# Reworked handling of the last two sequences: their residual rows held in the transpose staging buffers, and a shorter normalisation tail for the final one

A Trainium2 kernel in raw Bass, reviewed for correctness before it was run.

## The reference

~~~python
import numpy as np
import jax
import jax.numpy as jnp
def _softmax(x, axis=-1):
    return jax.nn.softmax(x, axis=axis)
def _gelu(x):
    return jax.nn.gelu(x, approximate=True)
def _silu(x):
    return jax.nn.silu(x)
def _sigmoid(x):
    return jax.nn.sigmoid(x)
def _layernorm(x, axis=-1, eps=1e-05):
    m = jnp.mean(x, axis=axis, keepdims=True)
    v = jnp.var(x, axis=axis, keepdims=True)
    return (x - m) / jnp.sqrt(v + eps)
def _scatter_add(tgt, idx, src, axis=0):
    return tgt.at[idx].add(src)
def _segment_sum(src, seg, n):
    return jax.ops.segment_sum(src, seg, n)
kernel_name = 'mk_cond_seq_d1_seqx_r2_f2cc4d'
def setup_inputs(seed: int=0):
    np.random.seed(seed)
    _w = jnp.asarray
    def _rec_inputs():
        import jax
        import jax.numpy as jnp
        _rk = jax.random.key(seed)
        x = -1.528e-05 + 0.9999 * jax.random.normal(jax.random.fold_in(_rk, 1), (128, 128, 1024), jnp.float32)
        _lenS = 128 - jax.random.randint(jax.random.fold_in(_rk, 7), (128,), 0, max(1, 128 // 4) + 1, jnp.int32)
        _lenS2 = 128 - jax.random.randint(jax.random.fold_in(_rk, 8), (128,), 0, max(1, 128 // 4) + 1, jnp.int32)
        itok_B_1_2 = jax.random.randint(jax.random.fold_in(_rk, 11), (128,), 1, 3, jnp.int32)
        return (x, itok_B_1_2)
    x, itok_B_1_2 = _rec_inputs()
    def _L0_cond_setup():
        import jax, jax.numpy as jnp
        import numpy as np
        H = 1024
        K = 512
        R = 3
        B = 8
        S = 1024
        LN_EPS = 1e-05
        key = jax.random.key(seed)
        ks = jax.random.split(key, 8)
        sd_d = 1.0 / np.sqrt(H)
        sd_u = 1.0 / np.sqrt(K)
        return {'role': jax.random.randint(ks[0], (B,), 0, R), 'hidden_states': jax.random.normal(ks[1], (B, S, H), dtype=jnp.float32), 'W_down': jax.random.uniform(ks[2], (R, H, K), jnp.float32, -sd_d, sd_d), 'b_down': jax.random.uniform(ks[3], (R, K), jnp.float32, -sd_d, sd_d), 'W_up': jax.random.uniform(ks[4], (R, K, H), jnp.float32, -sd_u, sd_u), 'b_up': jax.random.uniform(ks[5], (R, H), jnp.float32, -sd_u, sd_u), 'gamma': jnp.ones((R, H), jnp.float32), 'beta': jnp.zeros((R, H), jnp.float32)}
    _L0_cond_all = _L0_cond_setup()
    _L0_cond_in = {k: v for k, v in _L0_cond_all.items() if k in ('W_down', 'b_down', 'W_up', 'b_up', 'gamma', 'beta')}
    del _L0_cond_all
    return {'x': x, 'itok_B_1_2': itok_B_1_2, 'L0_cond_W_down': _L0_cond_in['W_down'], 'L0_cond_b_down': _L0_cond_in['b_down'], 'L0_cond_W_up': _L0_cond_in['W_up'], 'L0_cond_b_up': _L0_cond_in['b_up'], 'L0_cond_gamma': _L0_cond_in['gamma'], 'L0_cond_beta': _L0_cond_in['beta']}
def reference(x, itok_B_1_2, L0_cond_W_down, L0_cond_b_down, L0_cond_W_up, L0_cond_b_up, L0_cond_gamma, L0_cond_beta):
    import jax
    import jax.numpy as jnp
    def _L0_cond_ref(role, hidden_states, W_down, b_down, W_up, b_up, gamma, beta):
        import jax, jax.numpy as jnp
        import numpy as np
        H = 1024
        K = 512
        R = 3
        B = 8
        S = 1024
        LN_EPS = 1e-05
        h = jnp.einsum('bsh,bhk->bsk', hidden_states, W_down[role]) + b_down[role][:, None, :]
        h = jax.nn.gelu(h, approximate=False)
        u = jnp.einsum('bsk,bkh->bsh', h, W_up[role]) + b_up[role][:, None, :]
        y = hidden_states + u
        mean = jnp.mean(y, axis=-1, keepdims=True)
        var = jnp.mean(jnp.square(y - mean), axis=-1, keepdims=True)
        yn = (y - mean) * jax.lax.rsqrt(var + LN_EPS)
        return yn * gamma[role][:, None, :] + beta[role][:, None, :]
    x = _L0_cond_ref(itok_B_1_2, x, L0_cond_W_down, L0_cond_b_down, L0_cond_W_up, L0_cond_b_up, L0_cond_gamma, L0_cond_beta)
    return x
_drawn_inputs = setup_inputs
def setup_inputs(seed=0):
    import zlib
    import numpy as np
    out = dict(_drawn_inputs(seed))
    spreads = {'L0_cond_gamma': (1.0, 0.2), 'L0_cond_beta': (0.0, 0.1)}
    factors = {'L0_cond_b_down': 8.0}
    for name, (base, spread) in spreads.items():
        noise = np.random.default_rng([zlib.crc32(name.encode()), seed]).standard_normal(out[name].shape)
        drawn = base * np.exp(spread * noise) if base else spread * noise
        out[name] = jnp.asarray(drawn.astype(out[name].dtype))
    for name, factor in factors.items():
        out[name] = (out[name] * factor).astype(out[name].dtype)
    return out
~~~

## The kernel before

This version passed the check below.

~~~python
from contextlib import ExitStack
import concourse.bass as bass
from concourse import mybir
F32 = mybir.dt.float32
F32R = mybir.dt.float32r
I32 = mybir.dt.int32
ALU = mybir.AluOpType
ACT = mybir.ActivationFunctionType
P = 128
BLK = 32
NQ = P // BLK
LN_EPS = 1e-05
NEWTON = 3
RSQRT_SEED = 0x5F3759DF - (1 << 22) - (1 << 30)
def adapter_kernel(nc, x, role, W_down, b_down, W_up, b_up, gamma, beta, out):
    B, T, H = x.shape
    R, _, K = W_down.shape
    FC, PC = H, H // 2
    assert T == P and B <= P and B % 4 == 0 and B >= 16 and R == 3
    HC = H // P
    KC = K // P
    QH = H // NQ
    QK = K // NQ
    NH = H // 512
    DN = HC * K // PC
    UN = KC * H // PC
    FD = HC * K // FC
    FU = KC * H // FC
    EARLY = FD // 2
    LATE = FD + FU // 2
    HEAD = 8
    RING = 4
    with ExitStack() as ctx:
        def sb(name, shape, dt=F32):
            return ctx.enter_context(nc.sbuf_tensor(name, shape, dt))
        def psum(name, cols):
            return ctx.enter_context(nc.psum_tensor(name, [P, cols], F32))
        def sem(name):
            return ctx.enter_context(nc.semaphore(name))
        wd_hi = sb("wd_hi", [P, 2 * HC * K], F32R)
        wd_lo = sb("wd_lo", [P, 2 * HC * K], F32R)
        wu_hi = sb("wu_hi", [P, 2 * KC * H], F32R)
        wu_lo = sb("wu_lo", [P, 2 * KC * H], F32R)
        BD, BU, GAMMA, BETA, PARAMS = 0, K, K + H, K + 2 * H, K + 3 * H
        params = sb("params", [P, 2 * PARAMS])
        x_quad = [sb(f"x_quad{i}", [P, NQ, QH]) for i in range(2)]
        xT_raw = sb("xT_raw", [P, HC, T])
        xT_hi = sb("xT_hi", [P, HC, T], F32R)
        xT_lo = sb("xT_lo", [P, HC, T], F32R)
        h = sb("h", [P, K])
        h_dram = nc.dram_tensor("h_dram", [P, K], F32, kind="Internal").ap()
        h_quad = sb("h_quad", [P, NQ, QK])
        hT_hi = sb("hT_hi", [P, KC, T], F32R)
        hT_lo = sb("hT_lo", [P, KC, T], F32R)
        row = [sb(f"row{i}", [P, H]) for i in range(RING)]
        w_raw = [sb(f"w_raw{i}", [P, PC]) for i in range(2)]
        ysum = sb("ysum", [P, 2])
        neg_mean = sb("neg_mean", [P, 2])
        sqsum = sb("sqsum", [P, 2])
        neg_half_var = sb("neg_half_var", [P, 2])
        rstd = [sb(f"rstd{n}", [P, 2]) for n in range(NEWTON + 1)]
        rstd_sq = sb("rstd_sq", [P, 2])
        factor = sb("factor", [P, 2])
        last_sum = sb("last_sum", [P, NH])
        NUMBER, WEIGHTS_AT, PARAMS_AT, WHEN_SPLIT, WHEN_LOADED, ROWS = range(6)
        table = sb("table", [1, ROWS * B + 1], I32)
        role_col = sb("role_col", [P, 1], I32)
        iota_col = sb("iota_col", [P, 1], I32)
        rank = sb("rank", [P, 1])
        key_col = sb("key_col", [P, 1])
        n_first_col = sb("n_first_col", [P, 1])
        opener = sb("opener", [P, 3])
        step_col = sb("step_col", [P, 1])
        slot_col = sb("slot_col", [P, 1])
        order_cols = sb("order_cols", [P, ROWS])
        scratch = x_quad[1][:, :, :].rearrange("p g f -> p (g f)")
        role_row, iota_row, key_row, cmp_row, onehot = (scratch[:, n * P:n * P + B] for n in range(5))
        role_row, iota_row = role_row.bitcast(I32), iota_row.bitcast(I32)
        p_down = psum("p_down", K)
        p_hT = psum("p_hT", KC * T)
        p_up = [psum(f"p_up{i}", H) for i in range(2)]
        p_sq = psum("p_sq", H)
        roles_loaded, iotas_ready = sem("roles_loaded"), sem("iotas_ready")
        sort_step, order_ready = sem("sort_step"), sem("order_ready")
        order_in_psum, table_ready = sem("order_in_psum"), sem("table_ready")
        first_raw = [sem(f"first_raw{i}") for i in range(RING)]
        first_hi, first_split = sem("first_hi"), sem("first_split")
        pool_raw = [sem(f"pool_raw{i}") for i in range(2)]
        pool_hi, pieces_split = sem("pool_hi"), sem("pieces_split")
        bias_loaded, params_loaded, slot_free = sem("bias_loaded"), sem("params_loaded"), sem("slot_free")
        quad_loaded = [sem(f"quad_loaded{i}") for i in range(2)]
        row_loaded = [sem(f"row_loaded{i}") for i in range(RING)]
        stored = [sem(f"stored{i}") for i in range(RING)]
        x_transposed, x_hi_ready, x_lo_ready = sem("x_transposed"), sem("x_hi_ready"), sem("x_lo_ready")
        down_done, biased, gelu_done = sem("down_done"), sem("biased"), sem("gelu_done")
        h_stored, h_quad_loaded = sem("h_stored"), sem("h_quad_loaded")
        h_transposed, h_hi_ready, h_lo_ready = sem("h_transposed"), sem("h_hi_ready"), sem("h_lo_ready")
        up_done, x_plus_bias, y_ready, mean_ready = sem("up_done"), sem("x_plus_bias"), sem("y_ready"), sem("mean_ready")
        squared, scaled, out_ready = sem("squared"), sem("scaled"), sem("out_ready")
        last_half_up, last_step, last_out = sem("last_half_up"), sem("last_step"), sem("last_out")
        half_var_ready = sem("half_var_ready")
        rstd_ready = [sem(f"rstd_ready{n}") for n in range(NEWTON + 1)]
        square_ready = [sem(f"square_ready{n}") for n in range(NEWTON)]
        factor_ready = [sem(f"factor_ready{n}") for n in range(NEWTON)]
        def seq(i, k, d):
            return i + k + d, 8 * i + 16 * ((k + d) // 2), (k + d) % 2
        def turn(i, k, d):
            return 4 * i + 16 * ((k + d) // RING), (k + d) % RING
        def live(b):
            return not isinstance(b, int) or 0 <= b < B
        def late(b, least):
            return not isinstance(b, int) or b >= least
        def is_last(b):
            return isinstance(b, int) and b == B - 1
        def is_step(i, k, n):
            return isinstance(i, int) and i + k == n
        def turned(i, k):
            b = i + k - 2
            return b + 1 if isinstance(b, int) and b >= B - 2 else b
        def split_h(b):
            if isinstance(b, int) and b >= B - 2:
                c = (b - B + 2) * KC
                return xT_hi[:, c:c + KC, :], xT_lo[:, c:c + KC, :]
            return hT_hi[:, :, :], hT_lo[:, :, :]
        def flat(t):
            return t.rearrange("p c t -> p (c t)")
        def pipeline(eng, body, first, last):
            for i in range(first, HEAD):
                body(i - i % RING, i % RING)
            with eng.Fori(HEAD, B - RING, RING) as i:
                for k in range(RING):
                    body(i, k)
            for i in range(B - RING, last + 1):
                body(i - i % RING, i % RING)
        def look_up(eng, line, b, least, most):
            at = line * B + b
            src = table[0:1, at:at + 1] if isinstance(b, int) else table[0:1, bass.ds(at, 1)]
            return eng.value_load(src, min_val=least, max_val=most)
        def cols(t, start, size):
            return t[:, start:start + size] if isinstance(start, int) else t[:, bass.ds(start, size)]
        wd_view = W_down.rearrange("r (q c a) k -> r q a c k", q=NQ, a=BLK)
        wu_view = W_up.rearrange("r (q c a) h -> r q a c h", q=NQ, a=BLK)
        h_view = h_dram.rearrange("(g t) (q f) -> q t g f", g=NQ, q=NQ)
        x_view = x.rearrange("b (g t) (q f) -> b q t g f", g=NQ, q=NQ)
        block = ctx.enter_context(nc.Block())
        @block.sync
        def _(sp):
            sp.dma_start(role_row[0:B, :], role.partition_broadcast(B)).then_inc(roles_loaded, 16)
            sp.dma_start(role_col[0:B, :], role.rearrange("(b o) -> b o", o=1)).then_inc(roles_loaded, 16)
            def load_first(n):
                buf = row[n % RING]
                if n >= RING:
                    sp.wait_ge(first_split, n - RING + 1)
                for q in range(NQ):
                    if n < FD:
                        w = FC // K
                        dst = buf[BLK * q:BLK * q + BLK, 0:FC].rearrange("p (c k) -> p c k", c=w)
                        sp.dma_start(dst, wd_view[R - 1, q, :, n * w:n * w + w, :]).then_inc(first_raw[n % RING], 16)
                    else:
                        sp.dma_start(buf[BLK * q:BLK * q + BLK, 0:FC], wu_view[R - 1, q, :, n - FD, :]).then_inc(
                            first_raw[n % RING], 16)
            for n in range(EARLY):
                load_first(n)
            sp.wait_ge(table_ready, 1)
            def load_row(b, ring16, ring):
                n = look_up(sp, NUMBER, b, 0, B - 1)
                if late(b, RING):
                    sp.wait_ge(stored[ring], ring16)
                else:
                    sp.wait_ge(first_split, FD + FU - RING + ring + 1)
                sp.dma_start(row[ring][:, :], x[bass.ds(n, 1), :, :].rearrange("o t h -> (o t) h")).then_inc(
                    row_loaded[ring], 16)
            def body(i, k):
                b, _, par = seq(i, k, 2)
                if live(b):
                    n = look_up(sp, NUMBER, b, 0, B - 1)
                    if late(b, 2):
                        sp.wait_ge(x_transposed, b - 1)
                    elif b == 1:
                        sp.wait_ge(table_ready, 2)
                    for q in range(NQ):
                        src = x_view[bass.ds(n, 1), q].rearrange("o t g f -> (o t) g f")
                        sp.dma_start(x_quad[par][BLK * q:BLK * q + BLK, :, :], src).then_inc(quad_loaded[par], 16)
                if isinstance(i, int) and i + k < 0:
                    for n in (range(EARLY, LATE), range(LATE, FD + FU))[i + k + 2]:
                        load_first(n)
                b, _, _ = seq(i, k, -1)
                if live(b):
                    sp.wait_ge(h_stored, 16 * b + 16)
                    if late(b, 1):
                        sp.wait_ge(h_transposed, b)
                    for q in range(NQ):
                        sp.dma_start(h_quad[BLK * q:BLK * q + BLK, :, :], h_view[q]).then_inc(h_quad_loaded, 16)
                b, _, _ = seq(i, k, -4)
                if live(b):
                    ring = turn(i, k, -4)[1]
                    n = look_up(sp, NUMBER, b, 0, B - 1)
                    if is_last(b):
                        for half in range(NH):
                            at = slice(half * 512, half * 512 + 512)
                            sp.wait_ge(last_out, half + 1)
                            sp.dma_start(out[bass.ds(n, 1), :, at].rearrange("o t h -> (o t) h"),
                                         row[ring][:, at]).then_inc(stored[ring], 16)
                    else:
                        sp.wait_ge(out_ready, b + 2)
                        sp.dma_start(out[bass.ds(n, 1), :, :].rearrange("o t h -> (o t) h"), row[ring][:, :]).then_inc(
                            stored[ring], 16)
                b, _, _ = seq(i, k, -1)
                if live(b) and not is_last(b):
                    load_row(b, *turn(i, k, -1))
                b, _, _ = seq(i, k, 0)
                if live(b):
                    if late(b, 1):
                        sp.wait_ge(h_quad_loaded, 16 * NQ * b)
                    sp.wait_ge(gelu_done, b + 1)
                    sp.dma_start(h_dram[:, :], h[:, :]).then_inc(h_stored, 16)
                if is_last(b):
                    load_row(b, 16 * (b // RING), b % RING)
            body(-2, 0)
            pipeline(sp, body, -1, B + 3)
            for ring in range(RING):
                sp.wait_ge(stored[ring], 16 * (B // RING) + (16 * (NH - 1) if ring == (B - 1) % RING else 0))
        @block.gpsimd
        def _(pool):
            pool.iota(iota_row[0:B, :], [[1, B]], base=0, channel_multiplier=0).then_inc(iotas_ready, 1)
            pool.iota(iota_col[:, :], [[0, 1]], base=0, channel_multiplier=1).then_inc(iotas_ready, 1)
            pool.memset(opener[:, 0:2], 0.0).then_inc(pieces_split, 1)
            def load_bias(step):
                at = step % 2 * PARAMS + BD
                pool.dma_start(params[:, at:at + K], b_down[R - 1 - step].partition_broadcast(P)).then_inc(bias_loaded, 16)
            def load_params(step):
                for at, src in ((BU, b_up), (GAMMA, gamma), (BETA, beta)):
                    at += step % 2 * PARAMS
                    pool.dma_start(params[:, at:at + H], src[R - 1 - step].partition_broadcast(P)).then_inc(params_loaded, 16)
            load_bias(0)
            pool.wait_ge(first_split, FD)
            load_params(0)
            pool.wait_ge(first_split, FD + FU)
            pool.wait_ge(table_ready, 2)
            n_first = pool.value_load(table[0:1, ROWS * B:ROWS * B + 1], min_val=0, max_val=B)
            def split_piece(par, raw_count, count, hi, lo, start):
                pool.wait_ge(pool_raw[par], raw_count)
                pool.tensor_copy(cols(hi, start, PC), w_raw[par][:, :]).then_inc(pool_hi, 1)
                pool.wait_ge(pool_hi, count)
                pool.tensor_tensor(cols(lo, start, PC), w_raw[par][:, :], cols(hi, start, PC).bitcast(F32),
                                   ALU.subtract).then_inc(pieces_split, 1)
            for step in range(1, R):
                r, slot = R - 1 - step, step % 2
                pool.wait_ge(bias_loaded, 16 * step)
                pool.wait_ge(params_loaded, 48 * step)
                if step == 2:
                    pool.wait_ge(first_split, FD + FU)
                    pool.wait_ge(up_done, n_first + 1)
                    pool.wait_ge(out_ready, n_first + 1)
                    pool.tensor_tensor(opener[:, 0:1], opener[:, 0:1], opener[:, 1:2], ALU.add).then_inc(slot_free, 1)
                    pool.wait_ge(slot_free, 1)
                load_bias(step)
                load_params(step)
                raw0 = (step - 1) * (DN // 2 + UN // 2) * 64
                done = (step - 1) * (DN + UN)
                with pool.Fori(0, DN // 2) as m:
                    for par in range(2):
                        for q in range(NQ):
                            src = wd_view[r, q, :, bass.ds(2 * m + par, 1), :].rearrange("a c k -> a (c k)")
                            pool.dma_start(w_raw[par][BLK * q:BLK * q + BLK, :], src).then_inc(pool_raw[par], 16)
                    for par in range(2):
                        split_piece(par, raw0 + 64 * m + 64, done + 2 * m + par + 1, wd_hi, wd_lo,
                                    slot * HC * K + 2 * PC * m + PC * par)
                    pool.wait_ge(pieces_split, done + 2 * m + 3)
                raw0 += DN // 2 * 64
                done += DN
                with pool.Fori(0, UN // 2) as m:
                    for par in range(2):
                        for q in range(NQ):
                            src = wu_view[r, q, :, bass.ds(m, 1), PC * par:PC * par + PC].rearrange("a c h -> a (c h)")
                            pool.dma_start(w_raw[par][BLK * q:BLK * q + BLK, :], src).then_inc(pool_raw[par], 16)
                    for par in range(2):
                        split_piece(par, raw0 + 64 * m + 64, done + 2 * m + par + 1, wu_hi, wu_lo,
                                    slot * KC * H + 2 * PC * m + PC * par)
                    pool.wait_ge(pieces_split, done + 2 * m + 3)
        def first_piece(n):
            buf = row[n % RING][:, 0:FC]
            count = 16 * NQ * (n // RING + 1)
            if n < FD:
                return buf, wd_hi[:, n * FC:n * FC + FC], wd_lo[:, n * FC:n * FC + FC], count
            m = n - FD
            return buf, wu_hi[:, m * FC:m * FC + FC], wu_lo[:, m * FC:m * FC + FC], count
        @block.scalar
        def _(act):
            act.wait_ge(pieces_split, 1)
            act.activation(factor[:, 0:1], opener[:, 0:1], ACT.Gelu)
            def round_first(n):
                buf, hi, lo, count = first_piece(n)
                act.wait_ge(first_raw[n % RING], count)
                act.activation(hi, buf, ACT.Copy).then_inc(first_hi, 1)
            for n in range(EARLY):
                round_first(n)
            act.wait_ge(x_transposed, 1)
            act.activation(xT_hi[:, :, :], xT_raw[:, :, :], ACT.Copy).then_inc(x_hi_ready, 1)
            for n in range(EARLY, LATE):
                round_first(n)
            def round_h(b):
                act.wait_ge(h_transposed, b + 1)
                if isinstance(b, int) and b >= B - 2:
                    act.wait_ge(down_done, B)
                elif late(b, 1):
                    act.wait_ge(up_done, b + 1)
                act.activation(flat(split_h(b)[0]), p_hT[:, :], ACT.Copy).then_inc(h_hi_ready, 1)
            def body(i, k):
                b = turned(i, k)
                if live(b):
                    round_h(b)
                b, _, par = seq(i, k, -3)
                if live(b):
                    act.wait_ge(mean_ready, b + 1)
                    act.activation(p_sq[:, :], row[turn(i, k, -3)[1]][:, :], ACT.Square, bias=neg_mean[:, par:par + 1],
                                   accum_out=sqsum[:, par:par + 1]).then_inc(squared, 1)
                b, _, par = seq(i, k, 1)
                if live(b):
                    act.wait_ge(x_transposed, b + 1)
                    act.wait_ge(down_done, b)
                    act.activation(xT_hi[:, :, :], xT_raw[:, :, :], ACT.Copy).then_inc(x_hi_ready, 1)
                b, _, par = seq(i, k, 0)
                if live(b):
                    act.wait_ge(biased, b + 1)
                    act.activation(h[:, :], h[:, :], ACT.Gelu).then_inc(gelu_done, 1)
                if is_step(i, k, B - 1):
                    round_h(B - 2)
                if isinstance(i, int) and i + k == 0:
                    for n in range(LATE, FD + FU):
                        round_first(n)
                b, _, par = seq(i, k, -3)
                if live(b):
                    one = slice(par, par + 1)
                    v = neg_half_var[:, one]
                    act.wait_ge(squared, b + 1)
                    act.activation(v, sqsum[:, one], ACT.Copy, scale=-0.5 / H, bias=-0.5 * LN_EPS).then_inc(half_var_ready, 1)
                    act.wait_ge(half_var_ready, b + 1)
                    act.activation(rstd[0][:, one].bitcast(I32), v.bitcast(I32), ACT.Copy, scale=-0.5,
                                   bias=float(RSQRT_SEED)).then_inc(rstd_ready[0], 1)
                    for n in range(NEWTON):
                        r = rstd[n][:, one]
                        act.wait_ge(rstd_ready[n], b + 1)
                        act.activation(rstd_sq[:, one], r, ACT.Square).then_inc(square_ready[n], 1)
                        act.wait_ge(square_ready[n], b + 1)
                        act.activation(factor[:, one], rstd_sq[:, one], ACT.Copy, scale=v, bias=1.5).then_inc(factor_ready[n], 1)
                        act.wait_ge(factor_ready[n], b + 1)
                        act.activation(rstd[n + 1][:, one], r, ACT.Copy, scale=factor[:, one]).then_inc(rstd_ready[n + 1], 1)
            pipeline(act, body, 0, B + 2)
        @block.vector
        def _(dve):
            steps = [0]
            def chain(*group):
                for ins in group:
                    ins.then_inc(sort_step, 1)
                steps[0] += len(group)
                dve.wait_ge(sort_step, steps[0])
            dve.wait_ge(roles_loaded, 32)
            dve.wait_ge(iotas_ready, 2)
            chain(dve.tensor_scalar(key_row[0:B, :], role_row[0:B, :], 0, R - 1, ALU.max, ALU.min),
                  dve.tensor_scalar(key_col[0:B, :], role_col[0:B, :], 0, R - 1, ALU.max, ALU.min))
            chain(dve.tensor_scalar(cmp_row[0:B, :], key_row[0:B, :], float(R - 1), None, ALU.is_equal, ALU.add,
                                    accum_out=n_first_col[0:B, :]),
                  dve.tensor_scalar(step_col[0:B, :], key_col[0:B, :], -1.0, float(R - 1), ALU.mult, ALU.add))
            chain(dve.scalar_tensor_tensor(key_row[0:B, :], key_row[0:B, :], -float(B), iota_row[0:B, :], ALU.mult, ALU.add),
                  dve.scalar_tensor_tensor(key_col[0:B, :], key_col[0:B, :], -float(B), iota_col[0:B, :], ALU.mult, ALU.add),
                  dve.tensor_scalar(slot_col[0:B, :], step_col[0:B, :], -1.0, 2.0, ALU.mult, ALU.add))
            chain(dve.tensor_scalar(cmp_row[0:B, :], key_row[0:B, :], key_col[0:B, :], None, ALU.is_lt, ALU.add,
                                    accum_out=rank[0:B, :]),
                  dve.tensor_tensor(slot_col[0:B, :], step_col[0:B, :], slot_col[0:B, :], ALU.mult))
            dve.tensor_copy(order_cols[0:B, NUMBER:NUMBER + 1], iota_col[0:B, :])
            for line, col, scale, offset in ((WEIGHTS_AT, slot_col, HC * K, 0), (PARAMS_AT, slot_col, PARAMS, 0),
                                            (WHEN_SPLIT, step_col, DN + UN, 1), (WHEN_LOADED, step_col, 16, 16)):
                dve.tensor_scalar(order_cols[0:B, line:line + 1], col[0:B, :], float(scale), float(offset), ALU.mult, ALU.add)
            dve.tensor_scalar(onehot[0:B, :], iota_row[0:B, :], rank[0:B, :], None, ALU.is_equal).then_inc(order_ready, 1)
            chain(dve.tensor_copy(table[0:1, ROWS * B:ROWS * B + 1], n_first_col[0:1, :]))
            dve.wait_ge(order_in_psum, 1)
            dve.tensor_copy(table[0:1, 0:B], p_up[1][0:1, 0:B]).then_inc(table_ready, 1)
            dve.wait_ge(order_in_psum, 2)
            dve.tensor_copy(table[0:1, B:ROWS * B], p_up[0][0:1, 0:(ROWS - 1) * B]).then_inc(table_ready, 1)
            dve.memset(opener[:, 2:3], 0.0).then_inc(out_ready, 1)
            def split_first(n):
                buf, hi, lo, _ = first_piece(n)
                dve.wait_ge(first_hi, n + 1)
                dve.tensor_tensor(lo, buf, hi.bitcast(F32), ALU.subtract).then_inc(first_split, 1)
            def transpose_x(i, k):
                b, half16, par = seq(i, k, 0)
                dve.wait_ge(quad_loaded[par], NQ * half16 + 16 * NQ)
                if late(b, 1):
                    dve.wait_ge(x_lo_ready, b)
                dve.transpose(xT_raw[:, :, :].rearrange("p c (g t) -> p g c t", g=NQ),
                              x_quad[par][:, :, :].rearrange("p g (c a) -> p g c a", a=BLK)).then_inc(x_transposed, 1)
            def split_x(b):
                dve.wait_ge(x_hi_ready, b + 1)
                dve.tensor_tensor(xT_lo[:, :, :], xT_raw[:, :, :], xT_hi[:, :, :].bitcast(F32),
                                  ALU.subtract).then_inc(x_lo_ready, 1)
            for n in range(EARLY):
                split_first(n)
            transpose_x(0, 0)
            split_x(0)
            for n in range(EARLY, LATE):
                split_first(n)
            def transpose_h(b):
                dve.wait_ge(h_quad_loaded, 16 * NQ * b + 16 * NQ)
                if late(b, 1):
                    dve.wait_ge(h_lo_ready, b)
                dve.transpose(p_hT[:, :].rearrange("p (c g t) -> p g c t", c=KC, g=NQ),
                              h_quad[:, :, :].rearrange("p g (c a) -> p g c a", a=BLK)).then_inc(h_transposed, 1)
            def subtract_h(b):
                hi, lo = split_h(b)
                dve.wait_ge(h_hi_ready, b + 1)
                dve.tensor_tensor(flat(lo), p_hT[:, :], flat(hi).bitcast(F32), ALU.subtract).then_inc(h_lo_ready, 1)
            def add_bias(b, ring16, ring, at):
                dve.wait_ge(row_loaded[ring], ring16 + 16)
                dve.tensor_tensor(row[ring][:, :], row[ring][:, :], cols(params, at + BU, H),
                                  ALU.add).then_inc(x_plus_bias, 1)
            def body(i, k):
                at = {}
                for d in (-4, -3, -2, 0):
                    b = seq(i, k, d)[0]
                    if live(b):
                        at[d] = look_up(dve, PARAMS_AT, b, 0, PARAMS)
                b = seq(i, k, 0)[0]
                if live(b):
                    when_loaded = look_up(dve, WHEN_LOADED, b, 16, 16 * R)
                b, _, par = seq(i, k, -3)
                if live(b):
                    y = row[turn(i, k, -3)[1]]
                    dve.wait_ge(up_done, b + 2)
                    dve.wait_ge(x_plus_bias, b + 1)
                    dve.scalar_tensor_tensor(y[:, :], p_up[par][:, :], 1.0, y[:, :], ALU.mult, ALU.add,
                                             accum_out=ysum[:, par:par + 1]).then_inc(y_ready, 1)
                    dve.wait_ge(y_ready, b + 1)
                    dve.tensor_scalar(neg_mean[:, par:par + 1], ysum[:, par:par + 1], -1.0 / H, None,
                                      ALU.mult).then_inc(mean_ready, 1)
                b = turned(i, k)
                if live(b):
                    transpose_h(b)
                b, _, par = seq(i, k, -4)
                if live(b):
                    y = row[turn(i, k, -4)[1]]
                    dve.wait_ge(scaled, b + 1)
                    dve.wait_ge(rstd_ready[NEWTON], b + 1)
                    dve.scalar_tensor_tensor(y[:, :], y[:, :], rstd[NEWTON][:, par:par + 1],
                                             cols(params, at[-4] + BETA, H), ALU.mult, ALU.add).then_inc(out_ready, 1)
                b = turned(i, k)
                if live(b):
                    subtract_h(b)
                if live(seq(i, k, 1)[0]):
                    transpose_x(i, k + 1)
                b = seq(i, k, 0)[0]
                if live(b):
                    dve.wait_ge(bias_loaded, when_loaded)
                    if late(b, 1):
                        dve.wait_ge(params_loaded, 3 * when_loaded)
                        dve.wait_ge(h_stored, 16 * b)
                    dve.wait_ge(down_done, b + 1)
                    dve.tensor_tensor(h[:, :], p_down[:, :], cols(params, at[0] + BD, K), ALU.add).then_inc(biased, 1)
                if is_step(i, k, B - 1):
                    transpose_h(B - 2)
                b = seq(i, k, -2)[0]
                if live(b) and not (isinstance(b, int) and b >= B - 2):
                    if not late(b, 1):
                        dve.wait_ge(params_loaded, 3 * look_up(dve, WHEN_LOADED, b, 16, 16 * R))
                    add_bias(b, *turn(i, k, -2), at[-2])
                if is_step(i, k, B - 1):
                    subtract_h(B - 2)
                if live(seq(i, k, 1)[0]):
                    split_x(seq(i, k, 1)[0])
                if isinstance(i, int) and i + k == 0:
                    for n in range(LATE, FD + FU):
                        split_first(n)
                b, _, par = seq(i, k, -3)
                if live(b):
                    y = row[turn(i, k, -3)[1]]
                    dve.wait_ge(squared, b + 1)
                    dve.scalar_tensor_tensor(y[:, :], y[:, :], neg_mean[:, par:par + 1],
                                             cols(params, at[-3] + GAMMA, H), ALU.add, ALU.mult).then_inc(scaled, 1)
                if is_step(i, k, B - 1) or is_step(i, k, B):
                    b = turned(i, k) + (1 if is_step(i, k, B - 1) else 0)
                    add_bias(b, 16 * (b // RING), b % RING, look_up(dve, PARAMS_AT, b, 0, PARAMS))
            pipeline(dve, body, 0, B + 1)
            b, par, ring = B - 1, (B - 1) % 2, (B - 1) % RING
            at_before, at_last = (look_up(dve, PARAMS_AT, n, 0, PARAMS) for n in (b - 1, b))
            y = row[ring]
            dve.wait_ge(x_plus_bias, b + 1)
            dve.wait_ge(last_half_up, 1)
            dve.scalar_tensor_tensor(y[:, 0:512], p_up[par][:, 0:512], 1.0, y[:, 0:512], ALU.mult, ALU.add,
                                     accum_out=last_sum[:, 0:1]).then_inc(last_step, 1)
            dve.wait_ge(up_done, b + 2)
            dve.scalar_tensor_tensor(y[:, 512:H], p_up[par][:, 512:H], 1.0, y[:, 512:H], ALU.mult, ALU.add,
                                     accum_out=last_sum[:, 1:2]).then_inc(last_step, 1)
            dve.wait_ge(last_step, 2)
            dve.tensor_scalar(neg_mean[:, par:par + 1], last_sum[:, 0:1], last_sum[:, 1:2], -1.0 / H, ALU.add,
                              ALU.mult).then_inc(mean_ready, 1)
            before = row[(b - 1) % RING]
            dve.wait_ge(scaled, b)
            dve.wait_ge(rstd_ready[NEWTON], b)
            dve.scalar_tensor_tensor(before[:, :], before[:, :], rstd[NEWTON][:, 1 - par:2 - par],
                                     cols(params, at_before + BETA, H), ALU.mult, ALU.add).then_inc(out_ready, 1)
            dve.wait_ge(squared, b + 1)
            dve.scalar_tensor_tensor(y[:, :], y[:, :], neg_mean[:, par:par + 1], cols(params, at_last + GAMMA, H),
                                     ALU.add, ALU.mult).then_inc(scaled, 1)
            dve.wait_ge(scaled, b + 1)
            dve.wait_ge(rstd_ready[NEWTON], b + 1)
            for half in range(NH):
                part = y[:, half * 512:half * 512 + 512]
                dve.scalar_tensor_tensor(part, part, rstd[NEWTON][:, par:par + 1], cols(params, at_last + BETA + half * 512, 512),
                                         ALU.mult, ALU.add).then_inc(last_out, 1)
        @block.tensor
        def _(pe):
            pe.wait_ge(order_ready, 1)
            pe.matmul(p_up[1][0:1, 0:B], order_cols[0:B, NUMBER:NUMBER + 1], onehot[0:B, :], start=True,
                      stop=True).then_inc(order_in_psum, 1)
            for n in range(ROWS - 1):
                mm = pe.matmul(p_up[0][0:1, n * B:n * B + B], order_cols[0:B, n + 1:n + 2], onehot[0:B, :], start=True, stop=True)
                if n == 0:
                    mm.then_inc(up_done, 1)
            mm.then_inc(order_in_psum, 1)
            pe.wait_ge(table_ready, 2)
            def product(dst, a_hi, a_lo, w_hi, w_lo, first, last):
                pe.matmul(dst, a_hi, w_hi, start=first, stop=False)
                pe.matmul(dst, a_hi, w_lo, start=False, stop=False)
                return pe.matmul(dst, a_lo, w_hi, start=False, stop=last)
            def body(i, k):
                at = {}
                for d in (-2, 0):
                    b = seq(i, k, d)[0]
                    if live(b):
                        at[d] = look_up(pe, WEIGHTS_AT, b, 0, HC * K)
                b = seq(i, k, 0)[0]
                if live(b):
                    when_split = look_up(pe, WHEN_SPLIT, b, 1, (R - 1) * (DN + UN) + 1)
                b, _, _ = seq(i, k, 0)
                if live(b):
                    pe.wait_ge(pieces_split, when_split)
                    pe.wait_ge(x_lo_ready, b + 1)
                    for c in range(HC):
                        if isinstance(b, int) and b == 0 and c % (FC // K) == 0:
                            pe.wait_ge(first_split, c // (FC // K) + 1)
                        mm = product(p_down[:, :], xT_hi[:, c, :], xT_lo[:, c, :], cols(wd_hi, at[0] + c * K, K),
                                     cols(wd_lo, at[0] + c * K, K), c == 0, c == HC - 1)
                    mm.then_inc(down_done, 1)
                b, _, par = seq(i, k, -2)
                if live(b):
                    if isinstance(b, int) and b == 0:
                        pe.wait_ge(first_split, FD + FU)
                    pe.wait_ge(h_lo_ready, b + 1)
                    if late(b, 2):
                        pe.wait_ge(y_ready, b - 1)
                    hi, lo = split_h(b)
                    for n in range(NH):
                        for c in range(KC):
                            off = at[-2] + c * H + n * 512
                            mm = product(p_up[par][:, n * 512:n * 512 + 512], hi[:, c, :], lo[:, c, :],
                                         cols(wu_hi, off, 512), cols(wu_lo, off, 512), c == 0, c == KC - 1)
                        if is_last(b) and n == 0:
                            mm.then_inc(last_half_up, 1)
                    mm.then_inc(up_done, 1)
            pipeline(pe, body, 0, B + 1)
_INS = ["x", "itok_B_1_2", "L0_cond_W_down", "L0_cond_b_down", "L0_cond_W_up", "L0_cond_b_up", "L0_cond_gamma", "L0_cond_beta"]
def kernel(**inputs):
    import numpy as _np
    import concourse.bacc as _bacc
    from concourse import mybir as _mybir
    from concourse.bass_utils import run_bass_kernel_spmd as _run
    nc = _bacc.Bacc("TRN2", target_bir_lowering=False, num_devices=1)
    arrays, args = {}, []
    for name in _INS:
        a = _np.ascontiguousarray(inputs[name])
        arrays[f"in_{name}"] = a
        args.append(nc.dram_tensor(f"in_{name}", a.shape, _mybir.dt.from_np(a.dtype), kind="ExternalInput").ap())
    out = nc.dram_tensor("out", inputs["x"].shape, _mybir.dt.float32, kind="ExternalOutput").ap()
    adapter_kernel(nc, *args, out)
    return _run(nc, [arrays], core_ids=[0]).results[0]["out"]
~~~

## The change

The change shortens the end of the pipeline. Once the last two sequences are transposed, their `x_quad` buffers are free, so the plain rows of x for those sequences are loaded there instead of waiting for a slot in the `row` ring, and their bias adds move earlier. For the very last sequence, the ScalarE Newton chain gives way to one `Sqrt`, whose table is loaded ahead by a dummy call. A VectorE reciprocal and one Newton step follow, and scale is now split into halves, as finish already was, so that the first store can leave sooner.

~~~diff
--- before.py
+++ after.py
@@ -61,8 +61,9 @@
         rstd = [sb(f"rstd{n}", [P, 2]) for n in range(NEWTON + 1)]
         rstd_sq = sb("rstd_sq", [P, 2])
         factor = sb("factor", [P, 2])
         last_sum = sb("last_sum", [P, NH])
+        last_std, last_seed, last_factor, last_rstd = (sb(f"last_{n}", [P, 1]) for n in ("std", "seed", "factor", "rstd"))
         NUMBER, WEIGHTS_AT, PARAMS_AT, WHEN_SPLIT, WHEN_LOADED, ROWS = range(6)
         table = sb("table", [1, ROWS * B + 1], I32)
         role_col = sb("role_col", [P, 1], I32)
         iota_col = sb("iota_col", [P, 1], I32)
@@ -97,8 +98,9 @@
         h_transposed, h_hi_ready, h_lo_ready = sem("h_transposed"), sem("h_hi_ready"), sem("h_lo_ready")
         up_done, x_plus_bias, y_ready, mean_ready = sem("up_done"), sem("x_plus_bias"), sem("y_ready"), sem("mean_ready")
         squared, scaled, out_ready = sem("squared"), sem("scaled"), sem("out_ready")
         last_half_up, last_step, last_out = sem("last_half_up"), sem("last_step"), sem("last_out")
+        last_std_ready = sem("last_std_ready")
         half_var_ready = sem("half_var_ready")
         rstd_ready = [sem(f"rstd_ready{n}") for n in range(NEWTON + 1)]
         square_ready = [sem(f"square_ready{n}") for n in range(NEWTON)]
         factor_ready = [sem(f"factor_ready{n}") for n in range(NEWTON)]
@@ -111,8 +113,12 @@
         def late(b, least):
             return not isinstance(b, int) or b >= least
         def is_last(b):
             return isinstance(b, int) and b == B - 1
+        def row_of(b, ring):
+            if isinstance(b, int) and b >= B - 2:
+                return x_quad[b % 2][:, :, :].rearrange("p g f -> p (g f)")
+            return row[ring][:, :]
         def is_step(i, k, n):
             return isinstance(i, int) and i + k == n
         def turned(i, k):
             b = i + k - 2
@@ -180,8 +186,13 @@
                         sp.wait_ge(table_ready, 2)
                     for q in range(NQ):
                         src = x_view[bass.ds(n, 1), q].rearrange("o t g f -> (o t) g f")
                         sp.dma_start(x_quad[par][BLK * q:BLK * q + BLK, :, :], src).then_inc(quad_loaded[par], 16)
+                elif b >= B:
+                    n = look_up(sp, NUMBER, b - 2, 0, B - 1)
+                    sp.wait_ge(x_transposed, b - 1)
+                    sp.dma_start(row_of(b - 2, 0), x[bass.ds(n, 1), :, :].rearrange("o t h -> (o t) h")).then_inc(
+                        quad_loaded[par], 16)
                 if isinstance(i, int) and i + k < 0:
                     for n in (range(EARLY, LATE), range(LATE, FD + FU))[i + k + 2]:
                         load_first(n)
                 b, _, _ = seq(i, k, -1)
@@ -199,24 +210,22 @@
                         for half in range(NH):
                             at = slice(half * 512, half * 512 + 512)
                             sp.wait_ge(last_out, half + 1)
                             sp.dma_start(out[bass.ds(n, 1), :, at].rearrange("o t h -> (o t) h"),
-                                         row[ring][:, at]).then_inc(stored[ring], 16)
+                                         row_of(b, ring)[:, at]).then_inc(stored[ring], 16)
                     else:
                         sp.wait_ge(out_ready, b + 2)
-                        sp.dma_start(out[bass.ds(n, 1), :, :].rearrange("o t h -> (o t) h"), row[ring][:, :]).then_inc(
+                        sp.dma_start(out[bass.ds(n, 1), :, :].rearrange("o t h -> (o t) h"), row_of(b, ring)).then_inc(
                             stored[ring], 16)
                 b, _, _ = seq(i, k, -1)
-                if live(b) and not is_last(b):
+                if live(b) and not (isinstance(b, int) and b >= B - 2):
                     load_row(b, *turn(i, k, -1))
                 b, _, _ = seq(i, k, 0)
                 if live(b):
                     if late(b, 1):
                         sp.wait_ge(h_quad_loaded, 16 * NQ * b)
                     sp.wait_ge(gelu_done, b + 1)
                     sp.dma_start(h_dram[:, :], h[:, :]).then_inc(h_stored, 16)
-                if is_last(b):
-                    load_row(b, 16 * (b // RING), b % RING)
             body(-2, 0)
             pipeline(sp, body, -1, B + 3)
             for ring in range(RING):
                 sp.wait_ge(stored[ring], 16 * (B // RING) + (16 * (NH - 1) if ring == (B - 1) % RING else 0))
@@ -312,9 +321,9 @@
                     round_h(b)
                 b, _, par = seq(i, k, -3)
                 if live(b):
                     act.wait_ge(mean_ready, b + 1)
-                    act.activation(p_sq[:, :], row[turn(i, k, -3)[1]][:, :], ACT.Square, bias=neg_mean[:, par:par + 1],
+                    act.activation(p_sq[:, :], row_of(b, turn(i, k, -3)[1]), ACT.Square, bias=neg_mean[:, par:par + 1],
                                    accum_out=sqsum[:, par:par + 1]).then_inc(squared, 1)
                 b, _, par = seq(i, k, 1)
                 if live(b):
                     act.wait_ge(x_transposed, b + 1)
@@ -325,13 +334,21 @@
                     act.wait_ge(biased, b + 1)
                     act.activation(h[:, :], h[:, :], ACT.Gelu).then_inc(gelu_done, 1)
                 if is_step(i, k, B - 1):
                     round_h(B - 2)
+                    act.activation(last_std[:, :], opener[:, 1:2], ACT.Sqrt)
                 if isinstance(i, int) and i + k == 0:
                     for n in range(LATE, FD + FU):
                         round_first(n)
                 b, _, par = seq(i, k, -3)
-                if live(b):
+                if is_last(b):
+                    v = neg_half_var[:, par:par + 1]
+                    act.wait_ge(squared, b + 1)
+                    act.activation(v, sqsum[:, par:par + 1], ACT.Copy, scale=-0.5 / H,
+                                   bias=-0.5 * LN_EPS).then_inc(half_var_ready, 1)
+                    act.wait_ge(half_var_ready, b + 1)
+                    act.activation(last_std[:, :], v, ACT.Sqrt, scale=-2.0).then_inc(last_std_ready, 1)
+                elif live(b):
                     one = slice(par, par + 1)
                     v = neg_half_var[:, one]
                     act.wait_ge(squared, b + 1)
                     act.activation(v, sqsum[:, one], ACT.Copy, scale=-0.5 / H, bias=-0.5 * LN_EPS).then_inc(half_var_ready, 1)
@@ -410,10 +427,13 @@
                 hi, lo = split_h(b)
                 dve.wait_ge(h_hi_ready, b + 1)
                 dve.tensor_tensor(flat(lo), p_hT[:, :], flat(hi).bitcast(F32), ALU.subtract).then_inc(h_lo_ready, 1)
             def add_bias(b, ring16, ring, at):
-                dve.wait_ge(row_loaded[ring], ring16 + 16)
-                dve.tensor_tensor(row[ring][:, :], row[ring][:, :], cols(params, at + BU, H),
+                if isinstance(b, int) and b >= B - 2:
+                    dve.wait_ge(quad_loaded[b % 2], 16 * NQ * (B // 2) + 16)
+                else:
+                    dve.wait_ge(row_loaded[ring], ring16 + 16)
+                dve.tensor_tensor(row_of(b, ring), row_of(b, ring), cols(params, at + BU, H),
                                   ALU.add).then_inc(x_plus_bias, 1)
             def body(i, k):
                 at = {}
                 for d in (-4, -3, -2, 0):
@@ -424,12 +444,12 @@
                 if live(b):
                     when_loaded = look_up(dve, WHEN_LOADED, b, 16, 16 * R)
                 b, _, par = seq(i, k, -3)
                 if live(b):
-                    y = row[turn(i, k, -3)[1]]
+                    y = row_of(b, turn(i, k, -3)[1])
                     dve.wait_ge(up_done, b + 2)
                     dve.wait_ge(x_plus_bias, b + 1)
-                    dve.scalar_tensor_tensor(y[:, :], p_up[par][:, :], 1.0, y[:, :], ALU.mult, ALU.add,
+                    dve.scalar_tensor_tensor(y, p_up[par][:, :], 1.0, y, ALU.mult, ALU.add,
                                              accum_out=ysum[:, par:par + 1]).then_inc(y_ready, 1)
                     dve.wait_ge(y_ready, b + 1)
                     dve.tensor_scalar(neg_mean[:, par:par + 1], ysum[:, par:par + 1], -1.0 / H, None,
                                       ALU.mult).then_inc(mean_ready, 1)
@@ -437,12 +457,12 @@
                 if live(b):
                     transpose_h(b)
                 b, _, par = seq(i, k, -4)
                 if live(b):
-                    y = row[turn(i, k, -4)[1]]
+                    y = row_of(b, turn(i, k, -4)[1])
                     dve.wait_ge(scaled, b + 1)
                     dve.wait_ge(rstd_ready[NEWTON], b + 1)
-                    dve.scalar_tensor_tensor(y[:, :], y[:, :], rstd[NEWTON][:, par:par + 1],
+                    dve.scalar_tensor_tensor(y, y, rstd[NEWTON][:, par:par + 1],
                                              cols(params, at[-4] + BETA, H), ALU.mult, ALU.add).then_inc(out_ready, 1)
                 b = turned(i, k)
                 if live(b):
                     subtract_h(b)
@@ -453,8 +473,10 @@
                     dve.wait_ge(bias_loaded, when_loaded)
                     if late(b, 1):
                         dve.wait_ge(params_loaded, 3 * when_loaded)
                         dve.wait_ge(h_stored, 16 * b)
+                    if is_last(b):
+                        add_bias(b - 1, 0, 0, look_up(dve, PARAMS_AT, b - 1, 0, PARAMS))
                     dve.wait_ge(down_done, b + 1)
                     dve.tensor_tensor(h[:, :], p_down[:, :], cols(params, at[0] + BD, K), ALU.add).then_inc(biased, 1)
                 if is_step(i, k, B - 1):
                     transpose_h(B - 2)
@@ -471,19 +493,18 @@
                     for n in range(LATE, FD + FU):
                         split_first(n)
                 b, _, par = seq(i, k, -3)
                 if live(b):
-                    y = row[turn(i, k, -3)[1]]
+                    y = row_of(b, turn(i, k, -3)[1])
                     dve.wait_ge(squared, b + 1)
-                    dve.scalar_tensor_tensor(y[:, :], y[:, :], neg_mean[:, par:par + 1],
+                    dve.scalar_tensor_tensor(y, y, neg_mean[:, par:par + 1],
                                              cols(params, at[-3] + GAMMA, H), ALU.add, ALU.mult).then_inc(scaled, 1)
-                if is_step(i, k, B - 1) or is_step(i, k, B):
-                    b = turned(i, k) + (1 if is_step(i, k, B - 1) else 0)
-                    add_bias(b, 16 * (b // RING), b % RING, look_up(dve, PARAMS_AT, b, 0, PARAMS))
+                if is_step(i, k, B - 1):
+                    add_bias(B - 1, 0, 0, at[0])
             pipeline(dve, body, 0, B + 1)
             b, par, ring = B - 1, (B - 1) % 2, (B - 1) % RING
             at_before, at_last = (look_up(dve, PARAMS_AT, n, 0, PARAMS) for n in (b - 1, b))
-            y = row[ring]
+            y = row_of(b, ring)
             dve.wait_ge(x_plus_bias, b + 1)
             dve.wait_ge(last_half_up, 1)
             dve.scalar_tensor_tensor(y[:, 0:512], p_up[par][:, 0:512], 1.0, y[:, 0:512], ALU.mult, ALU.add,
                                      accum_out=last_sum[:, 0:1]).then_inc(last_step, 1)
@@ -492,22 +513,36 @@
                                      accum_out=last_sum[:, 1:2]).then_inc(last_step, 1)
             dve.wait_ge(last_step, 2)
             dve.tensor_scalar(neg_mean[:, par:par + 1], last_sum[:, 0:1], last_sum[:, 1:2], -1.0 / H, ALU.add,
                               ALU.mult).then_inc(mean_ready, 1)
-            before = row[(b - 1) % RING]
+            before = row_of(b - 1, 0)
             dve.wait_ge(scaled, b)
             dve.wait_ge(rstd_ready[NEWTON], b)
             dve.scalar_tensor_tensor(before[:, :], before[:, :], rstd[NEWTON][:, 1 - par:2 - par],
                                      cols(params, at_before + BETA, H), ALU.mult, ALU.add).then_inc(out_ready, 1)
+            def scale(half):
+                at = half * 512
+                dve.scalar_tensor_tensor(y[:, at:at + 512], y[:, at:at + 512], neg_mean[:, par:par + 1],
+                                         cols(params, at_last + GAMMA + at, 512), ALU.add, ALU.mult).then_inc(scaled, 1)
+            def finish(half):
+                at = half * 512
+                dve.wait_ge(scaled, b + 1 + half)
+                dve.scalar_tensor_tensor(y[:, at:at + 512], y[:, at:at + 512], last_rstd[:, :],
+                                         cols(params, at_last + BETA + at, 512), ALU.mult, ALU.add).then_inc(last_out, 1)
             dve.wait_ge(squared, b + 1)
-            dve.scalar_tensor_tensor(y[:, :], y[:, :], neg_mean[:, par:par + 1], cols(params, at_last + GAMMA, H),
-                                     ALU.add, ALU.mult).then_inc(scaled, 1)
-            dve.wait_ge(scaled, b + 1)
-            dve.wait_ge(rstd_ready[NEWTON], b + 1)
-            for half in range(NH):
-                part = y[:, half * 512:half * 512 + 512]
-                dve.scalar_tensor_tensor(part, part, rstd[NEWTON][:, par:par + 1], cols(params, at_last + BETA + half * 512, 512),
-                                         ALU.mult, ALU.add).then_inc(last_out, 1)
+            scale(0)
+            dve.wait_ge(last_std_ready, 1)
+            dve.reciprocal(last_seed[:, :], last_std[:, :]).then_inc(last_step, 1)
+            dve.wait_ge(last_step, 3)
+            dve.tensor_scalar(last_factor[:, :], last_seed[:, :], last_seed[:, :], neg_half_var[:, par:par + 1], ALU.mult,
+                              ALU.mult).then_inc(last_step, 1)
+            dve.wait_ge(last_step, 4)
+            dve.tensor_scalar(last_rstd[:, :], last_factor[:, :], 1.5, last_seed[:, :], ALU.add,
+                              ALU.mult).then_inc(last_step, 1)
+            dve.wait_ge(last_step, 5)
+            finish(0)
+            scale(1)
+            finish(1)
         @block.tensor
         def _(pe):
             pe.wait_ge(order_ready, 1)
             pe.matmul(p_up[1][0:1, 0:B], order_cols[0:B, NUMBER:NUMBER + 1], onehot[0:B, :], start=True,
~~~

## The check

The check is the build for the chip, then a run in the instruction-level simulator with its race detector on. The run must end, and the outputs must be finite and agree with the reference within bounds. The ways it can end:

A. it passes
B. a data race: two accesses to the same memory (SBUF, PSUM or DRAM) that nothing orders, a PSUM bank conflict among them
C. a semaphore race: a wait that different increments can meet, or an increment or clear that is not ordered with a wait and can change what the wait sees
D. deadlock or hang: instructions wait on each other for ever, whether the build finds the cycle, the simulator stops, or the run times out
E. NaN or inf turns up in an output or on the way
F. wrong values: finite, but they differ from the reference by more than the check allows
G. a read of memory that was never written or still holds another tile's data, or an access out of bounds
H. the build refuses the kernel: no space, an operand or instruction that the hardware rules do not allow, or a check of the builder such as low-precision accumulation
I. the chip stops the program with an error

## The review, before the run

Sizes: B=128, RING=4, NQ=4, FD=FU=4. Write s for `i + k`.

**SP's new row loads (least trusted).** The branch is `elif b >= B:` with b = s+2.
- s=126 gives b=128. It looks up sequence 126, waits `x_transposed >= 127` and loads `x_quad[0]`.
- s=127 gives b=129. It looks up sequence 127, waits for 128 and loads `x_quad[1]`.

Both are right. However, SP runs `pipeline(sp, body, -1, B + 3)`, so s goes on through 128..131 because the stores lag by four. The branch has no upper bound.

At s=128, b=130. `look_up(sp, NUMBER, b - 2, ...)` reads table entry 128, which is already the WEIGHTS_AT line. Then `sp.wait_ge(x_transposed, b - 1)` asks for 129.

Only `transpose_x` increments `x_transposed`: once before the pipeline, then while `live(seq(i, k, 1)[0])`, for b=1..127. The total is 128, so 129 never comes.

This wait stands ahead of everything else in SP's body at s=128. The `h_quad` load for b=127 is never issued, so VectorE stops in `transpose_h(127)` at `h_quad_loaded` 64·128. ScalarE and TensorE stop behind it. The outputs of 124..127 are never stored. No other line raises the semaphore or skips the branch.

**Order of bias adds.** At s=127 VectorE now runs `add_bias(126)`, then `add_bias(125)`, then `add_bias(127)`. The 126th increment of `x_plus_bias` therefore belongs to 126. At s=128, sequence 125 waits only for `x_plus_bias >= 126`, which does not strictly cover its own add into `row[1]`.

The same engine runs both in order, with `subtract_h(126)`, the scale of 124 and `add_bias(127)` between them. By the time `up_done >= 127` arrives, the count is probably already 128. A detector that credits only the increment named by the wait could report this before the run stalls. That is the main rival forecast.

**x_quad reuse.** The quad loads reach 64·64 = 4096 on each `quad_loaded`, and the row load takes it to 4112. `add_bias` waits `16 * NQ * (B // 2) + 16` = 4112. The row load follows the transpose that consumed 4096, so no increment can be mistaken. Safe for s=126 and 127.

**Progress up to s=127.** SP's two good loads need transposes that VectorE issues at s=125 and s=126. `add_bias(126)` and `add_bias(127)` wait only on those loads. No cycle.

**Tail counts.**
- `scaled` is 127 before the tail. `scale(0)` makes 128 and `scale(1)` makes 129, matching `b + 1 + half`.
- `last_step` runs 2, 3, 4, 5, as waited.
- `rstd_ready[NEWTON]` is needed only up to 127.
- `out_ready` reaches 128 for sequence 126.
- `stored` totals are unchanged.

**Tail data.** `neg_half_var` is written before `last_std_ready`, which VectorE awaits. `scale(0)` waits for `squared`, so ScalarE has finished reading the row. The dummy write of `last_std` is separated from the real one by later ScalarE waits. The last Gelu precedes the dummy `Sqrt`.

**Numerics.** v = -0.5(var+eps), so `scale=-2.0` gives sqrt(var+eps). The result is seed·(1.5 + v·seed²), a correct Newton step. The ScalarE activation page reports a measured square-root error of tens of ULP, which one step repairs.

**Space.** The large tiles take about 207 KiB. Four more [P, 1] tiles add 128 bytes even if each is padded to 32, within the roughly 208 KiB usable.

**Reads.** `opener[:, 1:2]` was memset and awaited through `pieces_split`. `row_of` returns whole rows that were loaded first.

Chances: A 2%, B 13%, C 2%, D 78%, E 1%, F 1%, G 1%, H 2%, I 0%.

Forecast: D.

## The result

The version failed with a data race.

~~~text
RaceCondition: Single-core race (core 0)
READ(row1) without proper synchronization with prior op WRITE(row1) which is DVE instruction #1289, but this READ is only synchronized with DVE instructions through #1288.
Prior Instruction I-3827 : DVE TensorTensor out=[dt.float32@row1_set:[[1024, 128], [1, 1024]]] in=[dt.float32@row1_set:[[1024, 128], [1, 1024]], dt.float32@params_set:R[DVE_tmp_3832][[7168, 128], [1, 1024]]] op=AluOpType.add  update:S[x_plus_bias]++1
Current Instruction I-3881 : DVE TensorScalarPtr wait:S[x_plus_bias]>=126 out=[dt.float32@row1_set:[[1024, 128], [1, 1024]], dt.float32@ysum_set+1:[[2, 128], [1, 1]]] in=[dt.float32@p_up1_set:[[1024, 128], [1, 1024]], 1, dt.float32@row1_set:[[1024, 128], [1, 1024]]] op0=AluOpType.mult reverse0=False op1=AluOpType.add reverse1=False apply_transpose=False is_tensor_scalar_addr=False is_scalar_tensor_tensor=True is_tensor_tensor_scan=False negate_second_output=False  update:S[y_ready]++1
~~~

## The repair

A later version passed the same check. Against the failing version:

~~~diff
--- before.py
+++ after.py
@@ -187,7 +187,7 @@
                     for q in range(NQ):
                         src = x_view[bass.ds(n, 1), q].rearrange("o t g f -> (o t) g f")
                         sp.dma_start(x_quad[par][BLK * q:BLK * q + BLK, :, :], src).then_inc(quad_loaded[par], 16)
-                elif b >= B:
+                elif B <= b < B + 2:
                     n = look_up(sp, NUMBER, b - 2, 0, B - 1)
                     sp.wait_ge(x_transposed, b - 1)
                     sp.dma_start(row_of(b - 2, 0), x[bass.ds(n, 1), :, :].rearrange("o t h -> (o t) h")).then_inc(
@@ -436,9 +436,9 @@
                                   ALU.add).then_inc(x_plus_bias, 1)
             def body(i, k):
                 at = {}
-                for d in (-4, -3, -2, 0):
+                for d in (-4, -3, -2, -1, 0):
                     b = seq(i, k, d)[0]
-                    if live(b):
+                    if live(b) and (d != -1 or is_step(i, k, B - 1)):
                         at[d] = look_up(dve, PARAMS_AT, b, 0, PARAMS)
                 b = seq(i, k, 0)[0]
                 if live(b):
@@ -447,7 +447,7 @@
                 if live(b):
                     y = row_of(b, turn(i, k, -3)[1])
                     dve.wait_ge(up_done, b + 2)
-                    dve.wait_ge(x_plus_bias, b + 1)
+                    dve.wait_ge(x_plus_bias, b + 2 if isinstance(b, int) and b == B - 3 else b + 1)
                     dve.scalar_tensor_tensor(y, p_up[par][:, :], 1.0, y, ALU.mult, ALU.add,
                                              accum_out=ysum[:, par:par + 1]).then_inc(y_ready, 1)
                     dve.wait_ge(y_ready, b + 1)
@@ -475,7 +475,7 @@
                         dve.wait_ge(params_loaded, 3 * when_loaded)
                         dve.wait_ge(h_stored, 16 * b)
                     if is_last(b):
-                        add_bias(b - 1, 0, 0, look_up(dve, PARAMS_AT, b - 1, 0, PARAMS))
+                        add_bias(b - 1, 0, 0, at[-1])
                     dve.wait_ge(down_done, b + 1)
                     dve.tensor_tensor(h[:, :], p_down[:, :], cols(params, at[0] + BD, K), ALU.add).then_inc(biased, 1)
                 if is_step(i, k, B - 1):
~~~

## Which parts matter

Each of these was run through the same check:

- only the part of the repair at lines 190 to 190 (from `elif b >= B:`) of the failing version: failed with a data race, as before
- only the part of the repair at lines 439 to 441 (from `for d in (-4, -3, -2, 0):`) of the failing version: failed with a data race, as before
- only the part of the repair at lines 450 to 450 (from `dve.wait_ge(x_plus_bias, b + 1)`) of the failing version: deadlocked ("DeadlockException: Deadlock detected! / simulate(): machine quiescent with 5 timeline(s) still parked — deadlock: /   core 0 I-2219: parked on SemWait { wait: SyncWait { sync_type: semaphore, id: 137, ant_name: Some("h_transposed"), wait_mode: sem_ge_imm, wait_value: Some(128), wait_reg: None }, receive_overhead_ns: 4 }")
- the repair without its part at lines 190 to 190 (from `elif b >= B:`) of the failing version: deadlocked ("DeadlockException: Deadlock detected! / simulate(): machine quiescent with 5 timeline(s) still parked — deadlock: /   core 0 I-2219: parked on SemWait { wait: SyncWait { sync_type: semaphore, id: 137, ant_name: Some("h_transposed"), wait_mode: sem_ge_imm, wait_value: Some(128), wait_reg: None }, receive_overhead_ns: 4 }")
- the repair without its part at lines 450 to 450 (from `dve.wait_ge(x_plus_bias, b + 1)`) of the failing version: failed with a data race, as before
- the repair without its part at lines 478 to 478 (from `add_bias(b - 1, 0, 0, look_up(dve, PARAMS_AT, b - 1, 0, PARAMS))`) of the failing version: passed the check

## Why

**The fault.** The change moves the bias add of sequence 126 ahead of that of 125, while the reader of 125 keeps a wait that counts adds in sequence order. Take B = 128 and s = `i + k`.

Through s = 126 VectorE has added the bias for sequences 0 to 124, so `x_plus_bias` stands at 125. At s = 127 its body issues, in code order:

- `add_bias(b - 1, 0, 0, look_up(dve, PARAMS_AT, b - 1, 0, PARAMS))` under `if is_last(b):`, for 126. This is increment 126.
- `transpose_h(B - 2)`.
- `add_bias(b, *turn(i, k, -2), at[-2])` for 125, into `row[1]` because 125 % 4 = 1. This is increment 127.
- `subtract_h(B - 2)`, then the gamma step of 124.
- `add_bias(B - 1, 0, 0, at[0])` for 127. This is increment 128.

At s = 128 the first VectorE work is the y step of 125. It executes `dve.wait_ge(x_plus_bias, b + 1)`, that is, 126. Increment 126 belongs to sequence 126, so nothing the reader waits for covers the add into `row[1]`. Its other wait, `up_done` at 127, comes from TensorE and depends on `subtract_h(125)`, which is older than that add.

The message matches. The reader has `wait:S[x_plus_bias]>=126`, reads `row1` and `p_up1`, writes its sum to `ysum_set+1`, and the prior write is an add into `row1`. "Only through #1288" fits `transpose_h(126)`. That op stands just before the add, and ScalarE's `h_hi_ready`, awaited in `subtract_h(126)`, covers it. The message does not name #1288.

**A second fault behind it.** The branch `elif b >= B:` has no upper bound, and SP's pipeline runs to s = 131. At s = 128, b = 130, SP executes `sp.wait_ge(x_transposed, b - 1)` for 129, but VectorE makes only 128 transposes.

In SP's code this wait stands before the `h_quad` load of 127. In VectorE's code `transpose_h(127)` waits for that load (`h_quad_loaded` at 8192). In ScalarE's code `round_h(127)` waits for that transpose, `h_transposed` at 128, which is the parked wait printed.

The race comes first because VectorE's y step of 125 precedes `transpose_h(127)` in the same body and needs nothing from SP's blocked load.

**The repair.**

- Line 450 waits for `b + 2` = 127 at b = 125, exactly the increment of the add into `row[1]`. It is a real ordering and cures the race. Applied alone it exposes the deadlock; the repair without it still races.
- Line 190, `elif B <= b < B + 2:`, keeps the branch to s = 126 and 127 and removes the deadlock. Alone it leaves the race; the repair without it deadlocks.
- Lines 439 to 441 and 478 replace an extra `look_up` by `at[-1]`. The repair without 478 passes, and lines 439 to 441 alone change nothing. They concern neither fault. Dropping both together is not run, but without 478 no line reads `at[-1]`.

**Not settled.** Whether the failing version would have read stale numbers in `row[1]` is not shown, since the detector stopped the run.

## On a chip

For the race, harm looks unlikely but is not excluded: the Trainium skill's VectorE page says a same-engine read after write is not made safe by the drain, yet its stale reads were between consecutive ops and one intervening op removed them, and here the code puts three VectorE ops between. The unbounded SP branch behind it would hang a chip, by the code alone, since no instruction brings `x_transposed` to 129; neither was run on a chip.

## The review in hindsight

The review named the cause of the race exactly: "The 126th increment of `x_plus_bias` therefore belongs to 126", with sequence 125's wait not covering "its own add into `row[1]`". It chose another letter. The deadlock it forecast is also real, and the run with only line 450 repaired shows it, but the failing run stops at the race before the deadlock shows.

The step that went wrong is the weight put on "By the time `up_done >= 127` arrives, the count is probably already 128." That is an argument from timing, and a detector judges by the orderings the waits establish. The review left it at "could report this before the run stalls" and gave B 13%.

Code order would have settled which comes first. In VectorE's body at s = 128, the block that reads `row[1]` stands before `transpose_h(b)`, where VectorE stops. Its two waits need only `add_bias(126)` and TensorE's up product of 125, both reached by s = 127 without SP's blocked load. So the racing read had to execute before VectorE stalled.

## What to carry to other kernels

When a change reorders work that increments a counting semaphore, recount which increment each waiter's number names; a wait of `b + 1` may not cover the work of b once the increments no longer come in the order of b. A same-engine wait that names an earlier op does not by itself order a later one, however much work lies between, as far as the race detector is concerned. When a branch is added to a body whose pipeline runs extra draining trips, check its condition at each of those trips. When two faults are found, follow the code order and the waits of the engines involved to see which one shows first.
